# A change to a kernel

A Trainium2 kernel in Tile. Each change is traced through the code before it is run; then its result is given, and at the end why.

## The inputs

From the reference program:

~~~python
kernel_name = 'mk_adj_preln_d4_adj_64_f64ac3'
~~~

The reference program's inputs, by name, type and shape:

~~~text
x: float32 [16, 1024, 64]
adj: float32 [16, 1024, 1024]
nodemask: bool [16, 1024]
L0_gnn_W1: float32 [64, 64]
L0_gnn_b1: float32 [64]
L0_gnn_W2: float32 [64, 64]
L0_gnn_b2: float32 [64]
L0_gnn_W_ih: float32 [192, 64]
L0_gnn_b_ih: float32 [192]
L0_gnn_W_hh: float32 [192, 64]
L0_gnn_b_hh: float32 [192]
L1_gnn_kernel: float32 [64, 64]
L2_gnn_W1: float32 [64, 128]
L2_gnn_b1: float32 [128]
L2_gnn_W2: float32 [128, 64]
L2_gnn_b2: float32 [64]
~~~

## The kernel

This version passes the check below. Parts that the changes do not touch are left out, as marked.

~~~python
from contextlib import ExitStack
import concourse.bass as bass
import concourse.tile as tile
from concourse import mybir
from concourse.bass import ds
from concourse.masks import make_identity
from concourse._compat import with_exitstack
F32 = mybir.dt.float32
F16 = mybir.dt.float16
BF16 = mybir.dt.bfloat16
I32 = mybir.dt.int32
U8 = mybir.dt.uint8
AF = mybir.ActivationFunctionType
ALU = mybir.AluOpType
AX = mybir.AxisListType
P = 128
EPS = 1e-5
STRIP = 1
DEPTH = 5
# ... lines 20 to 27 left out
CODE = 8388608.0
NBITS = 1024.0
HEAVY = (
# ... lines 31 to 35 left out
    (88, 40, 15, 16, 12, 15),
)
# ... lines 38 to 46 stand in the diff
for _ts, _k in LIGHT:
    for _t in _ts:
        OFFS[_t] = sum(k for ts, k in LIGHT for t in ts if t < _t)
NLIGHT = sum(k * len(ts) for ts, k in LIGHT)
SEG_A, SEG_B, SEG_C = 26, 14, 16
CODES = {t: 8 * r for t, r in ROUNDS.items()}
COFF = {t: sum(CODES[q] for q in CODES if q < t) for t in CODES}
NCODES = sum(CODES.values())
NCX = 5 + 2 * P
USED = {1: 13, 2: 10, 3: 9, 4: 7, 5: 6, 6: 5, 7: 4}
NETS = (
# ... lines 58 to 61 left out
def odd_even_layers(n_keys):
    n = 1
    while n < n_keys:
        n *= 2
    layers, p = [], 1
    while p < n:
# ... lines 68 to 108 left out
        out, before = [], [a[:] for a in alive]
# ... lines 110 to 157 left out
class Order:
# ... lines 159 to 174 left out
    def after(self, engine, x):
        return self.ready.get(x, 0.0) + (0.27 if engine == "P" else 0.1 if engine == "T" else 0.035)
# ... lines 177 to 222 left out
class Pool:
    def __init__(self, pool, order, bufs):
        self.pool, self.order, self.bufs = pool, order, bufs
    def tile(self, shape, dtype, name, tag=None, bufs=None):
        kw = {} if bufs is None else {"bufs": bufs}
        if tag is not None:
            kw["tag"] = tag
        x = self.pool.tile(shape, dtype, name=name, **kw)
        slots = self.order.slots.setdefault((id(self), tag or name), [])
        n = bufs or self.bufs
        if len(slots) >= n:
            self.order.follows[x.tensor.name] = slots[-n]
        slots.append(x.tensor.name)
        return x
# ... lines 237 to 250 left out
    def close(self, x):
        self.order.open.remove(x.tensor.name)
# ... lines 253 to 339 left out
):
    nc = tc.nc
    B, N, H = x.shape
    NT = N // P
# ... lines 344 to 346 left out
    const = ctx.enter_context(tc.tile_pool(name="const", bufs=1))
    dram = ctx.enter_context(tc.tile_pool(name="dram", bufs=1, space=bass.MemoryType.DRAM))
    ident = const.tile([P, P], F32, name="ident")
# ... lines 350 to 413 left out
    def bias(i):
# ... lines 415 to 419 left out
    def lists_for_all():
        order = Order()
        V, A, T = Engine(nc.vector, "V", order), Engine(nc.scalar, "A", order), Engine(nc.tensor, "T", order)
        G_, S_ = Engine(nc.gpsimd, "P", order), Engine(nc.sync, "S", order)
        def pool(name, bufs, **kw):
            return Pool(main.enter_context(tc.tile_pool(name=name, bufs=bufs, **kw)), order, bufs)
        lc, st = pool("lc", 1), pool("st", DEPTH)
        ap_, wp, qp = pool("ap", 1), pool("wp", 1), pool("qp", 1)
        ps1 = pool("ps1", 4, space=bass.MemoryType.PSUM)
        ps2 = pool("ps2", 2, space=bass.MemoryType.PSUM)
        def bank(dtype=F32):
            return ps1.take([P, 512 * 4 // mybir.dt.size(dtype)], dtype, "bank")
# ... lines 432 to 506 left out
        back23 = lc.tile([P, 1], F32, name="back23")
# ... lines 508 to 516 left out
        NW = NLIGHT + NTOP
        kid = lc.tile([P, NW], F32, name="kid")
        for ts, k in LIGHT:
            o = OFFS[ts[0]]
            nc.gpsimd.iota(
                kid[:, o : o + k * len(ts)].rearrange("p (a k) -> p a k", k=k), [[0, len(ts)], [1, k]],
                base=0, channel_multiplier=0, allow_small_or_imprecise_dtypes=True,
            )
        nc.gpsimd.iota(kid[:, NLIGHT:NW], [[1, NTOP]], base=0, channel_multiplier=0, allow_small_or_imprecise_dtypes=True)
        wts = lc.tile([P, 3], F32, name="wts")
        for i in range(3):
            nc.vector.memset(wts[:, i : i + 1], QWEIGHTS[i])
        cap = lc.tile([P, NT], F32, name="cap")
        row = lc.tile([P, 1], F32, name="row")
        nc.gpsimd.iota(row, [[1, 1]], base=0, channel_multiplier=1, allow_small_or_imprecise_dtypes=True)
        step = lc.tile([P, 1], F32, name="step")
        nc.vector.memset(cap[:, 0:1], float(HEAVY[0][5]))
        for c, e in zip(HEAVY, HEAVY[1:]):
            nc.vector.tensor_scalar(step, row, float(e[0]), float(e[5] - c[5]), ALU.is_ge, ALU.mult)
            nc.vector.tensor_add(cap[:, 0:1], cap[:, 0:1], step)
        for t in range(1, NT):
            nc.vector.memset(cap[:, t : t + 1], float(USED[t] - 1))
        endm = lc.tile([P, 32], F16, name="endm")
        nc.vector.memset(endm, 0.0)
# ... lines 541 to 553 stand in the diff
                "adjT": dram.tile([N, N], F32, name=f"adjT{i}"),
            }
            D.append(d)
# ... lines 557 to 562 stand in the diff
        net16, at16, _ = in_two_buffers((16,), (16,), NET16)
        assert len(set(at16)) == 1
        assert not any(any(at[: kept[0]]) for (_, kept, _), (_, at, _) in zip(NETS, nets))
        def rounds(n, dst, vals, scratch, parts=P):
            for r in range(n):
                V.max(dst[0:parts, 8 * r : 8 * r + 8], vals[0:parts])
                yield ("V",)
                if r < n - 1:
                    V.match_replace(
                        scratch[0:parts], dst[0:parts, 8 * r : 8 * r + 8], vals[0:parts], 0.0
                    )
                    vals = scratch
        def load(b, S):
            d = D[b % DEPTH]
            nm8 = ap_.tile([P, NT], U8, name="nm8", bufs=2)
            S_.dma_start(nm8, nodemask[b])
            S["nm8"] = nm8
            strip = None
            for t in range(NT):
                yield after(f"a{b}.{t}")
# ... lines 583 to 586 left out
                for m in range(0, NT, 4):
                    yield "T", a
                    pt = yield from bank()
# ... lines 590 to 608 left out
        def fetch(b, S):
# ... lines 610 to 613 left out
        def codes(b, S):
            S["cx"] = cx = ap_.tile([P, NT, NCX], F16, name="cx", bufs=2)
# ... lines 616 to 642 left out
        def ranks(b, S):
            yield after(f"code{b}")
            cx, deg = S["cx"], S["deg"]
# ... lines 646 to 649 left out
            V.tensor_copy(cx[:, :, 3], deg)
            V.tensor_copy(cx[:, :, 4], nm)
# ... lines 652 to 656 left out
            pdr = yield from bank(F16)
# ... lines 658 to 661 left out
            ps1.close(pdr)
# ... lines 663 to 666 left out
                    kb[:, t * P : (t + 1) * P], sel[:, t * P : (t + 1) * P], drT, start=True, stop=True
                )
            sg = ap_.tile([P, NT], F32, name="sg", bufs=2)
            for t in range(NT):
                yield "A", kb
                junk = ap_.tile([P, N], BF16, name="junk", tag="oc", bufs=2)
                A.activation(
                    junk, kb, AF.Sign, bias=nkey[:, t : t + 1], accum_out=sg[:, t : t + 1]
                )
            ps2.close(kb)
            yield "V", sg
            S["posi"] = posi = st.tile([P, NT], I32, name="posi")
# ... lines 679 to 681 left out
            if b:
                yield after(f"masked{b - 1}")
            S["oh"] = oh = ap_.tile([P, NT, N], F16, name="oh")
# ... lines 685 to 691 stand in the diff
                yield "T", oh, cx
                pb = yield from permuted(oh, cx, (r,), NCX)
                yield "A", pb
                A.activation(info[:, r, :], pb[:, 0:5], AF.Copy, scale=0.125)
                A.copy(k01[:, r, :], pb[:, 5 : 5 + P])
                A.activation(cnt[:, r, :], pb[:, 5 + P : NCX], AF.Copy, scale=0.125)
                ps1.close(pb)
        def permuted(oh, cx, rs, w):
            pb = yield from bank()
            for i, r in enumerate(rs):
                o = pb[:, i * w : (i + 1) * w]
                T.matmul(o, ckl, ckey[:, 0:w], start=True, stop=False)
                for t in range(NT):
                    T.matmul(
# ... lines 706 to 712 stand in the diff
            raw = I32
            yield "V", info
            inf = info[:, 0:2, :]
            half_i = ap_.tile([P, 2], I32, name="half_i", bufs=2)
# ... lines 717 to 746 left out
                    )
                    yield ("V",)
# ... lines 749 to 755 stand in the diff
                    )
            yield ("V",)
# ... lines 758 to 761 left out
            def of8(c):
                return c[:, None, :].to_broadcast([P, 4, 8])
            def of4(v):
                return v[:, :, None].to_broadcast([P, 4, 8])
            y4 = ap_.tile([P, 4, 8], F32, name="y4", bufs=2)
            V.tensor_tensor(y4.bitcast(raw), of4(at4[:, 2]).bitcast(raw), of8(dpow).bitcast(raw), ALU.bitwise_and)
# ... lines 768 to 773 left out
            c4 = ap_.tile([P, 4, 8], F32, name="c4", bufs=2)
            V.tensor_tensor_scan(
                c4.rearrange("p a k -> p (a k)"), first8.rearrange("p a k -> p (a k)"),
# ... lines 777 to 779 left out
            V.tensor_tensor(c4, c4, of4(r4), ALU.is_equal)
            yield ("V",)
            V.tensor_mul(c4, c4, f4)
            yield ("V",)
            V.tensor_mul(y4, y4, c4)
            yield ("V",)
            cut = ap_.tile([P, 4], F32, name="cut", bufs=2)
            V.reduce_max(cut, y4, AX.X)
            yield ("V",)
            V.tensor_mul(c4, c4, of8(neg8))
            yield ("V",)
# ... lines 791 to 798 stand in the diff
                yield ("V",)
            pbs = []
            for i in range(2):
                q = yield from bank()
                pbs.append(q)
                T.matmul(q, ckl, cmask, start=True, stop=False)
            for t in range(2):
                for i in range(2):
                    yield ("V",)
                    oc = ap_.tile([P, N], F16, name="oc", bufs=2)
                    V.tensor_scalar(oc, iota1, cut[:, 2 * t + i : 2 * t + i + 1], None, ALU.is_equal)
                    yield "T", oc, E
                    for n in range(NT):
                        T.matmul(
                            pbs[n // 4][:, n % 4 * P : (n % 4 + 1) * P], oc[:, n * P : (n + 1) * P], E[:, t, :],
# ... lines 814 to 838 stand in the diff
                pb = yield from permuted(oh, cx, rs, w)
                yield "A", pb
                v = pb[:, 0 : len(rs) * w].rearrange("p (r c) -> p r c", c=w)
                A.copy(keys[:, rs[0] : rs[-1] + 1, :], v[:, :, 5:w])
                if rs[0]:
                    A.activation(info[:, rs[0] : rs[-1] + 1, :], v[:, :, 0:5], AF.Copy, scale=0.125)
                ps1.close(pb)
                if rs[0] == 0:
                    yield "V", keys, own
                    k2 = keys[:, 0:2, :]
                    V.tensor_tensor(k2.bitcast(raw), k2.bitcast(raw), own.bitcast(raw), ALU.bitwise_and)
                    yield ("V",)
# ... lines 851 to 870 stand in the diff
            yield ("V",)
            fl = ap_.tile([P, 10], F32, name="fl", bufs=2)
# ... lines 873 to 878 stand in the diff
            mh = ap_.tile([P, 256], F32, name="mh", tag="mk", bufs=1)
            yield from rounds(4, KH, ch, mh)
# ... lines 881 to 883 left out
            yield "V", sg2
            V.tensor_tensor(
                sg2.bitcast(raw), sg2.bitcast(raw),
                spow[:, :, None].to_broadcast([P, 2, P]).bitcast(raw), ALU.bitwise_and,
            )
            yield ("V",)
# ... lines 890 to 895 stand in the diff
            LB = ap_.tile([P, SEG_C], F16, name="LB", bufs=2)
            mra = ap_.tile([P, P], F16, name="mra", bufs=2)
            yield from rounds(2, LB, sc[:, 1, :], mra)
            yield "S", LB
            S_.dma_start(d["cl"][0:8, :].rearrange("r (s k) -> (r s) k", s=8), LA[64:128, 0:SEG_C])
            S_.dma_start(d["cl"][8:16, :].rearrange("r (s k) -> (r s) k", s=8), LB[0:64])
            cl = ap_.tile([16, 8 * SEG_C], F16, name="cl", bufs=2)
            yield "S", d["cl"]
            S_.dma_start(cl, d["cl"][:, :])
            cs = ap_.tile([P, 3], F32, name="cs", bufs=2)
            for i, v in enumerate((LA, LB, LH)):
                ja = ap_.tile([P, 32], F16, name="ja", bufs=1)
# ... lines 908 to 918 stand in the diff
                T.matmul(pl[:, 0:1], bsel[:, i, :], c16[:, i : i + 1], start=i == 0, stop=i == 1)
            m0 = ap_.tile([P, 1], F32, name="m0", bufs=2)
# ... lines 921 to 923 left out
            ps1.close(pl)
            cd = ap_.tile([P, 8 * NCODES], F32, name="cd", bufs=1)
            yield from decoded(cd, KL, NCODES)
# ... lines 927 to 929 left out
            yield from rounds(7, LC, cl, mrc, 16)
# ... lines 931 to 933 left out
            V.reduce_max(fl[:, 8:9], fe, AX.X)
# ... lines 935 to 937 left out
            base = 0
            for ci, (r0, nr, k, _, _, _) in enumerate(HEAVY):
                o = d["idx"][:, base : base + nr // 2 * k].rearrange("h (a k) -> a h k", k=k)
# ... lines 941 to 986 left out
            ps1.close(pih)
# ... lines 988 to 991 left out
            mx = ap_.tile([P, NW], F32, name="mx")
            for ts, k in LIGHT:
                o, n = OFFS[ts[0]], len(ts)
                g = mm[:, ts[0] : ts[-1] + 1]
                V.reduce_sum(g, nz[:, o : o + k * n].rearrange("p (a k) -> p a k", k=k), AX.X)
                yield ("V",)
                V.tensor_copy(
                    mx[:, o : o + k * n].rearrange("p (a k) -> p a k", k=k), g[:, :, None].to_broadcast([P, n, k])
# ... lines 1000 to 1003 left out
            V.reduce_max(flags[:, b : b + 1], fl, AX.X)
            yield ("V",)
            V.tensor_copy(mx[:, NLIGHT:NW], m0.to_broadcast([P, NTOP]))
# ... lines 1007 to 1013 stand in the diff
            A.activation(u, u, AF.Abs)
            for i in range(3):
                A.activation(
                    u[:, i, :], u[:, i, :], AF.Relu, bias=wts[:, i : i + 1], scale=-QWEIGHTS[i]
                )
            yield "V", u
            V.tensor_add(u[:, 0, :], u[:, 0, :], u[:, 1, :])
            yield ("V",)
# ... lines 1022 to 1037 stand in the diff
            V.reduce_sum(s, X, AX.X)
            V.tensor_scalar(s, s, -1.0 / H, None, ALU.mult)
            xc = wp.tile([P, NT, H], F32, name="ln_xc", tag="t2" + who, bufs=2)
            V.tensor_add(xc, X, over_h(s))
# ... lines 1042 to 1046 left out
            V.reduce_sum(v, sq, AX.X)
            yield "A", v
            A.activation(v, v, AF.Sqrt, bias=eps, scale=1.0 / H)
            yield "V", v
            V.reciprocal(v, v)
            if h is None:
# ... lines 1053 to 1057 left out
        def transposed(h, dst):
            for i in range(NH):
                yield "T", h
                pt = yield from bank()
# ... lines 1062 to 1066 left out
        def back(srcT):
            yield "T", srcT
            pa = yield from bank()
# ... lines 1070 to 1079 left out
            order.stages.insert(0, [f"stream{b}.{k}", tiles(), "S", (), None])
            return ams
        def propagated(b, h, k, ams, own=False):
# ... lines 1083 to 1085 left out
            for m in range(NT):
# ... lines 1087 to 1089 left out
                for i in range(NH):
                    sl = slice(i * 512, (i + 1) * 512)
                    T.matmul(
                        pm[i][0:nf], h[:, m, :], am[:, sl], start=(m == 0), stop=(m == NT - 1 and not own)
                    )
                wp.close(am)
            if own:
                for m in range(NT):
                    o = pm[m // 4][0:H, m % 4 * P : (m % 4 + 1) * P]
                    T.matmul(o, h[:, m, :], ident, start=False, stop=(m % 4 == 3))
            return big
        def evicted(pm, dst, func=AF.Copy, bias=0.0):
            for i in range(NH):
                q = pm[i] if isinstance(pm, list) else pm[:, i * 512 : (i + 1) * 512]
                yield "A", q
                A.activation(dst[:, i * 512 : (i + 1) * 512], q[0 : dst.shape[0], :], func, bias=bias)
                if isinstance(pm, list):
                    ps1.close(q)
            if not isinstance(pm, list):
                ps2.close(pm)
        def product(w, xT):
            pm = []
            for i in range(NH):
                q = yield from bank()
                T.matmul(q[0 : w.shape[1]], w, xT[:, i * 512 : (i + 1) * 512], start=True, stop=True)
# ... lines 1115 to 1121 stand in the diff
            yield from transposed(h, cat[0:H, :])
            yield "T", cat
# ... lines 1124 to 1127 left out
            p2 = yield from bank()
            T.matmul(p2, *bias(0), start=True, stop=False)
# ... lines 1130 to 1135 left out
            ps1.close(p2)
            pm = yield from propagated(b, m2x, 0, ams)
            yield "A", pm
            A.copy(m1T[H : H + 1, :], pm[H : H + 1, :])
            yield from evicted(pm, cat[H:P], AF.Relu)
            yield "T", m1T
            pr = yield from bank()
# ... lines 1143 to 1195 left out
            pa = yield from back(g1[0:H])
# ... lines 1197 to 1211 left out
        def gather_heavy(b, S):
# ... lines 1213 to 1215 left out
            S["hb"] = hb = [qp.tile([P, NSLOT], F32, name="hb0", bufs=2), None]
            base = 0
# ... lines 1218 to 1228 left out
            for c in range(NCOL + late):
# ... lines 1230 to 1238 left out
                if c % 4 == 0:
                    pt = yield from bank()
# ... lines 1241 to 1268 left out
        if True:
# ... lines 1270 to 1274 left out
            def merges(bufs, cur, width, p, unit, low=0):
                src, dst = bufs[cur], bufs[1 - cur]
# ... lines 1277 to 1314 left out
                while k >= 1:
                    src, dst = bufs[cur], bufs[1 - cur]
# ... lines 1317 to 1325 left out
        def network(plan, view, each=2):
            k = 0
            for step in plan:
                if step is None:
                    yield ("V",)
                    continue
                op, bi, bj, ob, i, dist, stp, nr, ln, c = step
                o = i if op == "min" else i + dist
                V.tensor_tensor(
                    view(ob, o, stp, nr, ln, c), view(bi, i, stp, nr, ln, c), view(bj, i + dist, stp, nr, ln, c),
# ... lines 1336 to 1338 left out
                if k % each == 0:
                    yield ("V",)
# ... lines 1341 to 1349 stand in the diff
                v = hb[bf]
                ap = [list(q) for q in v.ap]
                return bass.AP(
                    tensor=v.tensor, offset=v.offset + first,
                    ap=[ap[0], [16, NSLOT // 16], [stp, nr], [1, ln]],
# ... lines 1355 to 1357 left out
            ends = {16: cur}
            while p < 256:
                ns = [(n, c[3] == 2 * p and 2 * c[4] <= c[3]) for n, c in zip(sizes, HEAVY) if c[3] >= 2 * p]
                low = sum(n for n, half in ns if half)
# ... lines 1362 to 1386 stand in the diff
            ts, fills = NETS[g][0], nets[g][2]
            for q in range(len(ts)):
                for k, _, _, ln in strided_runs(sorted(k for f, k, t in fills if f == bf and t == q)):
                    A.copy(
                        x.rearrange("p (k w) -> p k w", w=len(ts) * H)[:, k : k + ln, q * H : (q + 1) * H],
                        pad[:, 0:H][:, None, :].to_broadcast([P, ln, H]),
                    )
        def gather_light(b, S, g):
            ts = NETS[g][0]
            n, width = USED[ts[0]], len(ts) * H
            S["s", g] = s = qp.tile([P, n * width], F32, name=f"s{g}", bufs=LIGHTBUFS[g])
            far(s, g, 0)
            yield "P", D[b % DEPTH]["tab"], S["idxL"]
            keys = s.rearrange("p (k w) -> p k w", w=width)
            for q, t in enumerate(ts):
                at = slice(q * H, (q + 1) * H)
                for j in range(USED[t]):
                    gather(b, keys[:, j, at], S["idxL"][:, OFFS[t] + j : OFFS[t] + j + 1])
                    yield ("P",)
        def sort_light(b, S, g):
            ts, kept, _ = NETS[g]
            n, width = USED[ts[0]], len(ts) * H
            plan = nets[g][0]
            bufs = [S["s", g], qp.tile([P, n * width], F32, name=f"o{g}", tag="other")]
            far(bufs[1], g, 1)
            def view(bf, first, stp, nr, ln, c):
                v = bufs[bf]
                ap = [list(q) for q in v.ap]
                inner = [[1, ln * width]] if c == len(ts) else [[width, ln], [1, c * H]]
                return bass.AP(
                    tensor=v.tensor, offset=v.offset + first * width, ap=[ap[0], [stp * width, nr]] + inner
                )
            yield from network(plan, view)
        def sum_light(b, S, g):
            d = D[b % DEPTH]
            ts, kept, _ = NETS[g]
            width = len(ts) * H
            keys = S["s", g].rearrange("p (k w) -> p k w", w=width)
            for k in range(kept[0]):
                yield "A", S["s", g], S["wl"]
                for q, t in enumerate(ts):
# ... lines 1428 to 1452 stand in the diff
            nm, rs = S["nm"], S["rs"]
            X = wp.tile([P, NT, H], F32, name="Xr")
            S_.dma_start(X, d["x1"].rearrange("(t p) h -> p t h", p=P))
            h2 = wp.tile([P, NT, H], F32, name="h2r")
            S_.dma_start(h2, d["tab"][1 : N + 1, :].rearrange("(t p) h -> p t h", p=P))
# ... lines 1458 to 1488 left out
            pa = yield from back(g3[0:H])
# ... lines 1490 to 1497 left out
            V.tensor_add(res, X, u3)
            yield "S", res
            S_.dma_start(out[b].rearrange("(t p) h -> p t h", p=P), res)
        def after(*names):
            return lambda: all(n in order.done for n in names)
        def loads(b, S):
            if b:
                yield after(f"load{b - 1}")
            if b >= DEPTH:
                yield after(f"rear{b - DEPTH}")
            yield from load(b, S)
        def fetching(b, S):
            if b:
                yield after(f"fetch{b - 1}")
            yield from fetch(b, S)
        def coding(b, S):
            if b:
                yield after(f"code{b - 1}")
            if b >= 2:
                yield after(f"masked{b - 2}")
# ... lines 1518 to 1527 stand in the diff
        def middle(b, S):
            if b:
                yield after(f"mid{b - 1}")
            yield after(f"load{b}")
            yield from dense01(b, S)
        def gathers(b, S):
            yield after(f"list{b}", f"mid{b}")
# ... lines 1535 to 1541 stand in the diff
                if b >= LIGHTBUFS[g]:
                    yield after(f"sum{b - LIGHTBUFS[g]}.{g}")
                yield from gather_light(b, S, g)
                yield f"gl{b}.{g}"
        def sorts(b, S):
            if b:
                yield after(f"sort{b - 1}")
            yield after(f"gh{b}")
# ... lines 1550 to 1558 stand in the diff
                yield from sum_light(b, S, g)
                yield f"sum{b}.{g}"
# ... lines 1561 to 1576 stand in the diff
        pf = ps1.tile([P, 512], F32, "bank", tag="bank0", bufs=1)
        nc.vector.tensor_scalar(flags, flags, 0.0, None, ALU.is_gt)
# ... lines 1579 to 1581 left out
        nc.vector.reduce_sum(tot, pf[0:1, 0:B], AX.X)
# ... lines 1583 to 1585 left out
    flag_d = dram.tile([B, 1], I32, name="flag_d")
    nc.sync.dma_start(flag_d.rearrange("b o -> o b"), flag_i[:, 0:B])
    state = ctx.enter_context(tc.tile_pool(name="state", bufs=1))
    ones_n = state.tile([P, N], BF16, name="ones_n")
    nc.vector.memset(ones_n, 1.0)
    ps1 = ctx.enter_context(tc.tile_pool(name="ps1", bufs=2, space=bass.MemoryType.PSUM))
    ps2 = ctx.enter_context(tc.tile_pool(name="ps2", bufs=3, space=bass.MemoryType.PSUM))
    def bank(dtype=F32):
        return ps1.tile([P, 512 * 4 // mybir.dt.size(dtype)], dtype, name="bank", tag="bank")
# ... lines 1595 to 1598 left out
    def one_graph(b):
        X = state.tile([P, NT, H], F32, name="X")
# ... lines 1601 to 1609 left out
        with tc.tile_pool(name="mask", bufs=1) as mp:
            nb = mp.tile([P, NT, N], BF16, name="nb")
            rank = mp.tile([P, NT, N], F16, name="rank")
            for t in range(NT):
# ... lines 1614 to 1617 left out
                pt = bank2()
# ... lines 1619 to 1638 left out
            cut = mp.tile([P, 2, NT], F32, name="cut")
# ... lines 1640 to 1674 left out
        with tc.tile_pool(name="work", bufs=1) as wp:
# ... lines 1676 to 1690 left out
            def transposed(h, dst):
                pt = bank2()
# ... lines 1693 to 1695 left out
            def aggregate(src):
                pa = bank()
# ... lines 1698 to 1766 left out
            pa = aggregate(tr)
# ... lines 1768 to 1777 left out
            while k <= N:
                j = k // 2
                while j >= 1:
                    src, dst = srt
                    if k == N and j == 1:
                        dst = last[:, 1 : N + 1]
# ... lines 1784 to 1805 left out
            with tc.tile_pool(name="chan", bufs=2) as cp:
# ... lines 1807 to 1855 left out
            pa = aggregate(h)
# ... lines 1857 to 1873 left out
_OUT = ((16, 1024, 64), "float32")
# ... lines 1875 to 1879 left out
):
# ... lines 1881 to 1905 left out
    for name, v in ins.items():
        v = _np.ascontiguousarray(v)
        arrays[f"in_{name}_dram"] = v
        args.append(nc.dram_tensor(f"in_{name}_dram", v.shape, mybir.dt.from_np(v.dtype), kind="ExternalInput").ap())
    args.append(nc.dram_tensor("out_dram", _OUT[0], mybir.dt.from_np(_np.dtype(_OUT[1])), kind="ExternalOutput").ap())
# ... lines 1911 to 1914 left out
~~~

## The check

Each version is built for the chip and then run in the instruction-level simulator with its race detector on. The run must end, and the outputs must be finite and agree with the reference within bounds. A version can fail by a data race, a semaphore race, a deadlock, NaN or inf, wrong values, a read of memory that it has not written, or a refusal by the build. The simulator fills memory that was never written with NaN and refuses most reads of bytes that still belong to an earlier tile. Tile gives a tile its slot at its first write; tiles of one tag take their slots in the order in which the code first writes them, while other ready work may be reordered; a deadlock over slots is found when the kernel is built.

## Change 1, to the kernel above

~~~diff
--- before.py
+++ after.py
@@ -38,9 +38,14 @@
 NLIST = sum(c[1] // 2 * c[2] for c in HEAVY)
 NFLAT = -(-NLIST // P) * P
 NSLOT = sum(c[1] // 2 * c[3] for c in HEAVY)
-NKEEP = sum(c[1] // 2 * c[4] for c in HEAVY)
 NCOL = NFLAT // P
 NTOP = max(c[4] for c in HEAVY)
+PLACES = [s // 2 if 2 * q <= s else s for _, _, _, s, q, _ in HEAVY]
+CHUNKS = []
+for _c, (_q, (_, _nr, _, _, _, _)) in enumerate(zip(PLACES, HEAVY)):
+    _n, _f = _nr // 2, P // _q
+    CHUNKS += [(_c, _a, min(_f, _n - _a)) for _a in range(0, _n, _f)]
+NCHUNK = len(CHUNKS)
 LIGHT = (((1,), 16), ((2, 3), 10), ((4, 5, 6, 7), 8))
 ROUNDS = {1: 2, 2: 2, 3: 1, 4: 1, 5: 1, 6: 1, 7: 1}
 OFFS = {}
@@ -541,13 +546,26 @@
         nc.vector.memset(endm[0:32, SEG_A : SEG_A + 1], 1.0)
         nc.vector.memset(endm[32:64, SEG_B : SEG_B + 1], 1.0)
         nc.vector.memset(endm[64:128, SEG_C - 1 : SEG_C], 1.0)
+        marks = {}
+        for q in sorted(set(PLACES)):
+            marks[q] = mark = lc.tile([P, 2 * H], F32, name=f"mark{q}")
+            nc.vector.memset(mark, 1.0)
+            for sign, off in ((1, 0), (-1, q - 1)):
+                nc.gpsimd.affine_select(
+                    out=mark, in_=mark, pattern=[[-sign * q, 2 * H]], compare_op=ALU.is_ge, fill=0.0,
+                    base=sign * q * H + off, channel_multiplier=sign,
+                )
+        def mark(k):
+            c, a, _ = CHUNKS[k]
+            pair = HEAVY[c][0] // 2 + a
+            return marks[PLACES[c]][:, H - pair : 2 * H - pair]
         D = []
         for i in range(DEPTH):
             d = {
                 "seg": dram.tile([32, P], F32, name=f"seg{i}"),
                 "cl": dram.tile([16, 8 * SEG_C], F16, name=f"cl{i}"),
                 "idx": dram.tile([2, NFLAT], F16, name=f"idx{i}"),
-                "wd": dram.tile([2, NKEEP], BF16, name=f"wd{i}"),
+                "wd": dram.tile([2, NCHUNK, P], F32, name=f"wd{i}"),
                 "tab": dram.tile([N + 1, H], F32, name=f"tab{i}"),
                 "agg": dram.tile([N, H], F32, name=f"agg{i}"),
                 "x1": dram.tile([N, H], F32, name=f"x1{i}"),
@@ -557,6 +575,9 @@
         fill_weights(wp)
         for d in D:
             nc.gpsimd.dma_start(d["tab"][0:1, :], pad[0:1, 0:H])
+            c, _, f = CHUNKS[-1]
+            if f * PLACES[c] < P:
+                nc.gpsimd.dma_start(d["wd"][:, NCHUNK - 1, f * PLACES[c] : P], marks[P][0:2, 0 : P - f * PLACES[c]])
             if NFLAT > NLIST:
                 nc.gpsimd.dma_start(d["idx"][:, NLIST:NFLAT], endm[96:98, 0 : NFLAT - NLIST])
         nets = [in_two_buffers([USED[t] for t in ts], kept, moves) for ts, kept, moves in NETS]
@@ -685,7 +706,7 @@
             for t in range(NT):
                 yield ("V",)
                 V.tensor_scalar(oh[:, t, :], iota1, pos1[:, t : t + 1], 8.0, ALU.is_equal, ALU.mult)
-            S["info"] = info = ap_.tile([P, NT, 5], F32, name="info", bufs=2)
+            S["info"] = info = ap_.tile([P, NT, 5], F32, name="info", bufs=3)
             S["cnt"] = cnt = ap_.tile([P, 2, P], F16, name="cnt", bufs=2)
             S["k01"] = k01 = ap_.tile([P, 2, P], F32, name="k01", bufs=1)
             for r in range(2):
@@ -706,7 +727,7 @@
                         o, oh[:, t, r * P : (r + 1) * P], cx[:, t, 0:w], start=False, stop=t == NT - 1
                     )
             return pb
-        def lists(b, S):
+        def cuts(b, S):
             d = D[b % DEPTH]
             yield after(f"rank{b}")
             info, k01, cnt, oh, cx = S["info"], S["k01"], S["cnt"], S["oh"], S["cx"]
@@ -749,7 +770,7 @@
             yield "V", k01
             for t in range(2):
                 for i in range(2):
-                    jk = ap_.tile([P, P], F32, name="jk", tag="mk")
+                    jk = ap_.tile([P, P], F32, name="jk")
                     V.scalar_tensor_tensor(
                         jk, iota_o, at[:, 0, t, i : i + 1], k01[:, t, :], ALU.is_equal, ALU.mult,
                         accum_out=at[:, 2, t, i : i + 1],
@@ -791,8 +812,6 @@
             bit = ap_.tile([P, 4], F32, name="bit", bufs=2)
             V.reduce_sum(bit, c4, AX.X)
             yield ("V",)
-            codes = ap_.tile([P, NT, P], F32, name="codes", tag="keys")
-            A.activation(codes, cx[:, :, 5 : 5 + P], AF.Copy, bias=CODE)
             E = ap_.tile([P, 2, P], F16, name="E", bufs=2)
             for t in range(2):
                 V.tensor_scalar(E[:, t, :], iota_o, info[:, t, 1:2], info[:, t, 2:3], ALU.is_equal, ALU.mult)
@@ -814,25 +833,27 @@
                             start=False, stop=t == i == 1 and n % 4 == 3,
                         )
             for i in range(2):
+                c4 = cx[:, 4 * i : 4 * i + 4, 5 : 5 + P]
+                codes = ap_.tile([P, 4, P], F32, name="codes")
+                A.activation(codes, c4, AF.Copy, bias=CODE)
                 yield "V", pbs[i], codes
-                ci = codes[:, 4 * i : 4 * i + 4, :].rearrange("p n o -> p (n o)")
+                ci = codes.rearrange("p n o -> p (n o)")
                 V.tensor_tensor(ci.bitcast(raw), ci.bitcast(raw), pbs[i].bitcast(raw), ALU.bitwise_and)
-                yield ("V",)
                 ps1.close(pbs[i])
                 yield "A", codes
-                A.activation(
-                    cx[:, 4 * i : 4 * i + 4, 5 : 5 + P], codes[:, 4 * i : 4 * i + 4, :], AF.Identity, bias=back23
-                )
-            own = ap_.tile([P, 2, P], F32, name="own", tag="cd")
+                A.activation(c4, codes, AF.Identity, bias=back23)
+            own = ap_.tile([P, 2, P], F32, name="own")
             for t in range(2):
-                o0 = ap_.tile([P, P], F32, name="o0", tag="mk")
+                o0 = ap_.tile([P, P], F32, name="o0", tag="jk")
                 V.tensor_scalar(own[:, t], iota_o, at[:, 0, t, 0:1], bit[:, 2 * t : 2 * t + 1], ALU.is_equal, ALU.mult)
                 yield ("V",)
                 V.tensor_scalar(o0, iota_o, at[:, 0, t, 1:2], bit[:, 2 * t + 1 : 2 * t + 2], ALU.is_equal, ALU.mult)
                 yield ("V",)
                 V.scalar_tensor_tensor(own[:, t], own[:, t], CODE + 256.0 * NBITS - 1.0, o0, ALU.add, ALU.add)
                 yield ("V",)
-            keys = ap_.tile([P, NT, P], F32, name="keys")
+            if b:
+                yield after(f"keyed{b - 1}")
+            S["keys"] = keys = ap_.tile([P, NT, P], F32, name="keys")
             w = 5 + P
             for rs in ((0, 1), (2, 3, 4), (5, 6, 7)):
                 yield "T", oh, cx
@@ -851,20 +872,23 @@
                     V.scalar_tensor_tensor(keys[:, 0, :], E[:, 0, :], -8.0, keys[:, 0, :], ALU.mult, ALU.add)
                     yield "S", keys
                     S_.dma_start(d["seg"][:, :], keys[0:32, 0, :])
-                    sg2 = ap_.tile([P, 2, P], F32, name="sg2", bufs=1)
+                    S["sg2"] = sg2 = ap_.tile([P, 2, P], F32, name="sg2", bufs=1)
                     yield "S", d["seg"]
                     for g in range(2):
                         S_.dma_start(
                             sg2[:, g, :], d["seg"][16 * g : 16 * g + 16, None, :].to_broadcast([16, 8, P])
                         )
             yield f"masked{b}"
+        def lists(b, S):
+            d = D[b % DEPTH]
+            info, keys, sg2, raw = S["info"], S["keys"], S["sg2"], I32
             def decoded(dst, codes, n):
-                y = ap_.tile([P, n, 8], F32, name="y", tag="y")
+                y = dst.rearrange("p (n k) -> p n k", k=8)
                 k = codes[:, :, None].to_broadcast([P, n, 8])
                 p8, c8 = (c[:, None, :].to_broadcast([P, n, 8]) for c in (dpow, dcol))
                 V.tensor_tensor(y.bitcast(raw), k.bitcast(raw), p8.bitcast(raw), ALU.bitwise_and)
                 yield ("V",)
-                V.tensor_sub(dst.rearrange("p (n k) -> p n k", k=8), y, c8)
+                V.tensor_sub(y, y, c8)
                 yield ("V",)
             LF = ap_.tile([P, NLIGHT + 1], F32, name="LF", bufs=1)
             V.memset(LF, 0.0)
@@ -873,6 +897,11 @@
             KH = ap_.tile([P, 32], F32, name="KH", bufs=1)
             mk = ap_.tile([P, P], F32, name="mk", bufs=1)
             yield from rounds(4, KH, keys[:, 0, :], mk)
+            KL = ap_.tile([P, NCODES], F32, name="KL", bufs=1)
+            for t in range(1, NT):
+                yield ("V",)
+                mk = ap_.tile([P, P], F32, name="mk", bufs=1)
+                yield from rounds(ROUNDS[t], KL[:, COFF[t] : COFF[t] + CODES[t]], keys[:, t, :], mk)
             ch = ap_.tile([P, 256], F32, name="ch", tag="cd", bufs=1)
             yield from decoded(ch, KH, 32)
             KH = ap_.tile([P, 32], F32, name="KH", bufs=1)
@@ -890,6 +919,7 @@
             sc = ap_.tile([P, 2, P], F16, name="sc", bufs=1)
             V.tensor_scalar(sc, sg2, scol[:, 0:1], 0.0, ALU.subtract, ALU.max)
             yield ("V",)
+            yield f"keyed{b}"
             LA = ap_.tile([P, 32], F16, name="LA", bufs=2)
             mra = ap_.tile([P, P], F16, name="mra", bufs=2)
             yield from rounds(4, LA, sc[:, 0, :], mra)
@@ -908,11 +938,6 @@
                 A.activation(ja[:, 0 : v.shape[1]], v, AF.Sign, accum_out=cs[:, i : i + 1])
             c16 = ap_.tile([P, 2], F16, name="c16", bufs=2)
             A.copy(c16, cs[:, 0:2])
-            KL = ap_.tile([P, NCODES], F32, name="KL", bufs=1)
-            for t in range(1, NT):
-                yield ("V",)
-                mk = ap_.tile([P, P], F32, name="mk", bufs=1)
-                yield from rounds(ROUNDS[t], KL[:, COFF[t] : COFF[t] + CODES[t]], keys[:, t, :], mk)
             yield "T", c16
             pl = yield from bank()
             for i in range(2):
@@ -1007,7 +1032,7 @@
             yield ("V",)
             V.tensor_scalar(mx, mx, -1.0, None, ALU.add)
             yield ("V",)
-            u = ap_.tile([P, 3, NW], F32, name="u", tag="y")
+            u = ap_.tile([P, 3, NW], F32, name="u", tag="cd")
             for i in range(3):
                 V.scalar_tensor_tensor(u[:, i, :], mx, -TAUS[i], kid, ALU.mult, ALU.add)
             yield "A", u
@@ -1022,16 +1047,20 @@
             S["wl"] = wl = st.tile([P, NLIGHT], F32, name="wl")
             V.tensor_add(wl, u[:, 0, 0:NLIGHT], u[:, 2, 0:NLIGHT])
             yield ("V",)
-            w = ap_.tile([P, NTOP], BF16, name="w", bufs=2)
+            w = ap_.tile([P, NTOP], F32, name="w", bufs=1)
             V.tensor_add(w, u[:, 0, NLIGHT:NW], u[:, 2, NLIGHT:NW])
             yield "S", w
-            base = 0
-            for r0, nr, _, _, q, _ in HEAVY:
-                S_.dma_start(
-                    d["wd"][:, base : base + nr // 2 * q].rearrange("h (a k) -> a h k", k=q),
-                    w[r0 : r0 + nr, 0:q],
-                )
-                base += nr // 2 * q
+            k = 0
+            while k < NCHUNK:
+                c, a, f = CHUNKS[k]
+                n = sum(e[0] == c and e[2] == f for e in CHUNKS[k:])
+                r0, q = HEAVY[c][0] + 2 * a, PLACES[c]
+                for e in range(k, k + n):
+                    S_.dma_start(
+                        d["wd"][:, e, 0 : f * q].rearrange("h (a k) -> a h k", k=q),
+                        w[r0 + 2 * f * (e - k) : r0 + 2 * f * (e - k + 1), 0:q],
+                    )
+                k += n
         def layernorm_relu(X, h=None, who="m"):
             yield "V", X
             s = wp.tile([P, NT], F32, name="ln_s", bufs=2)
@@ -1115,7 +1144,7 @@
                 pm.append(q)
             return pm
         def dense01(b, S):
-            X = wp.tile([P, NT, H], F32, name="X", bufs=2)
+            X = wp.tile([P, NT, H], F32, name="X", bufs=1)
             S_.dma_start(X, x[b].rearrange("(t p) h -> p t h", p=P))
             h = yield from layernorm_relu(X)
             cat = wp.tile([P, N], F32, name="cat")
@@ -1341,9 +1370,8 @@
         def sort_heavy(b, S):
             d = D[b % DEPTH]
             hb = S["hb"]
-            wb = qp.tile([P, NKEEP], BF16, name="wb", bufs=1)
-            for i in range(2):
-                S_.dma_start(wb[i * H : (i + 1) * H, :], d["wd"][i : i + 1, :].to_broadcast([H, NKEEP]))
+            S["wr"] = wr = qp.tile([2 * NCHUNK, P], F32, name="wr")
+            S_.dma_start(wr, d["wd"].rearrange("h c p -> (h c) p"))
             hb[1] = qp.tile([P, NSLOT], F32, name="hb1", tag="other")
             sizes = [c[1] // 2 * c[3] for c in HEAVY]
             def view(bf, first, stp, nr, ln, _):
@@ -1362,25 +1390,60 @@
                 cur = yield from merges(hb, cur, sum(n for n, _ in ns) - low, p, 1, low)
                 p *= 2
                 ends[p] = cur
-            agh = qp.tile([P, 64], F32, name="agh", bufs=2)
-            base = pair = kept = 0
-            for (_, nr, _, s, q, _), n in zip(HEAVY, sizes):
-                st_ = s // 2 if 2 * q <= s else s
-                v = hb[ends[s]][:, base : base + nr // 2 * st_].rearrange("p (a s) -> p a s", s=st_)[:, :, 0:q]
-                wv = wb[:, kept : kept + nr // 2 * q].rearrange("p (a s) -> p a s", s=q)
-                V.tensor_mul(v, v, wv)
-                V.reduce_sum(agh[:, pair : pair + nr // 2], v, AX.X)
-                yield ("V",)
-                base += n
-                kept += nr // 2 * q
-                pair += nr // 2
-            yield "T", agh
+            yield f"sorted{b}"
+            S["ends"] = hb[0], hb[1], ends
+        def sum_heavy(b, S):
+            d = D[b % DEPTH]
+            yield after(f"heavy{b}")
+            h0, h1, ends = S["ends"]
+            wr = S["wr"]
+            yield "T", wr
             pa = yield from bank()
-            T.transpose(pa[0:64, 0:P], agh, ident)
+            T.transpose(pa[:, 0 : 2 * NCHUNK], wr, ident[0 : 2 * NCHUNK, 0 : 2 * NCHUNK])
             yield "A", pa
+            wt = qp.tile([P, 2 * NCHUNK], F32, name="wt", bufs=1)
+            A.copy(wt, pa[:, 0 : 2 * NCHUNK])
+            ps1.close(pa)
+            bases, base = [], 0
+            for _, nr, _, s, q, _ in HEAVY:
+                bases.append(base)
+                base += nr // 2 * s
+            po = None
+            for k0 in range(0, NCHUNK, 4):
+                ks = range(k0, min(k0 + 4, NCHUNK))
+                yield "T", h0, h1
+                pt = yield from bank()
+                for k in ks:
+                    c, a, f = CHUNKS[k]
+                    q = PLACES[c]
+                    v = (h0, h1)[ends[HEAVY[c][3]]][:, bases[c] + a * q : bases[c] + (a + f) * q]
+                    T.transpose(pt[0 : f * q, (k - k0) * P : (k - k0 + 1) * P], v, ident)
+                    if k == NCHUNK - 1:
+                        yield f"summed{b}"
+                yield "A", pt, wt
+                hw = qp.tile([P, 4, P], F32, name="hw", bufs=1)
+                for k in ks:
+                    n = CHUNKS[k][2] * PLACES[CHUNKS[k][0]]
+                    for i in range(2):
+                        o = slice(i * H, (i + 1) * H)
+                        A.activation(
+                            hw[0:n, k - k0, o], pt[0:n, (k - k0) * P + i * H : (k - k0) * P + (i + 1) * H],
+                            AF.Copy, scale=wt[0:n, i * NCHUNK + k : i * NCHUNK + k + 1],
+                        )
+                    yield ("A",)
+                ps1.close(pt)
+                yield "T", hw
+                if po is None:
+                    po = yield from bank()
+                for k in ks:
+                    n = CHUNKS[k][2] * PLACES[CHUNKS[k][0]]
+                    T.matmul(
+                        po[0:H, 0:P], mark(k)[0:n, :], hw[0:n, k - k0, :], start=k == 0, stop=k == NCHUNK - 1
+                    )
+            yield "A", po
             aghT = qp.tile([64, P], F32, name="aghT", bufs=1)
-            A.copy(aghT, pa[0:64, 0:P])
-            ps1.close(pa)
+            A.copy(aghT, po[0:64, 0:P])
+            ps1.close(po)
             yield "S", aghT
             S_.dma_start(d["agg"][0:P, :].rearrange("(a h) c -> a (h c)", h=2), aghT)
         def far(x, g, bf):
@@ -1428,25 +1491,31 @@
                     if k < kept[q]:
                         v = keys[:, k, q * H : (q + 1) * H]
                         A.activation(v, v, AF.Copy, scale=S["wl"][:, OFFS[t] + k : OFFS[t] + k + 1])
-            yield "V", S["s", g]
-            count = [sum(k < c for c in kept) for k in range(kept[0])]
-            m = kept[0]
-            while m > 1:
-                h = (m + 1) // 2
-                k = h
-                while k < m:
-                    e = k
-                    while e < m and count[e] == count[k]:
-                        e += 1
-                    o = keys[:, k - h : e - h, 0 : count[k] * H]
-                    V.tensor_add(o, o, keys[:, k:e, 0 : count[k] * H])
-                    k = e
-                m = h
-                yield ("V",)
-            yield "S", S["s", g]
+            po = yield from bank()
+            for q in range(len(ts)):
+                for k in range(kept[q]):
+                    if k % 4 == 0:
+                        yield "T", S["s", g]
+                    T.matmul(
+                        po[0:H, q * P : (q + 1) * P], keys[:, k, q * H : (q + 1) * H], ident,
+                        start=k == 0, stop=k == kept[q] - 1,
+                    )
+            yield "A", po
+            sT = S["s", g][0:H, 0 : len(ts) * P]
+            A.copy(sT, po[0:H, 0 : len(ts) * P])
+            ps1.close(po)
+            yield "T", sT
+            po = yield from bank()
+            for q in range(len(ts)):
+                T.transpose(po[:, q * H : (q + 1) * H], sT[:, q * P : (q + 1) * P], ident[0:H, 0:H])
+            yield "A", po
+            sN = S["s", g][:, len(ts) * P : len(ts) * P + width]
+            A.copy(sN, po[:, 0:width])
+            ps1.close(po)
+            yield "S", sN
             S_.dma_start(
                 d["agg"][ts[0] * P : (ts[-1] + 1) * P, :].rearrange("(t p) h -> p t h", p=P),
-                keys[:, 0, :].rearrange("p (t h) -> p t h", h=H),
+                sN.rearrange("p (t h) -> p t h", h=H),
             )
         def dense23(b, S):
             d = D[b % DEPTH]
@@ -1518,10 +1587,17 @@
             yield after(f"s{b}.0")
             yield from codes(b, S)
         def ranking(b, S):
+            if b >= 3:
+                yield after(f"list{b - 3}")
             if b:
                 yield after(f"rank{b - 1}")
             yield from ranks(b, S)
+        def cutting(b, S):
+            if b:
+                yield after(f"cut{b - 1}")
+            yield from cuts(b, S)
         def listing(b, S):
+            yield after(f"masked{b}")
             if b:
                 yield after(f"list{b - 1}")
             yield from lists(b, S)
@@ -1535,7 +1611,7 @@
             if b:
                 yield after(f"gath{b - 1}")
             if b >= 2:
-                yield after(f"heavy{b - 2}")
+                yield after(f"summed{b - 2}")
             yield from gather_heavy(b, S)
             yield f"gh{b}"
             for g in range(len(NETS)):
@@ -1550,9 +1626,13 @@
             yield from sort_heavy(b, S)
             yield f"heavy{b}"
             for g in range(len(NETS)):
-                yield after(f"gl{b}.{g}")
+                yield after(f"gl{b}.{g}", f"summed{b}")
                 yield from sort_light(b, S, g)
                 yield f"light{b}.{g}"
+        def sumh(b, S):
+            if b:
+                yield after(f"sumh{b - 1}")
+            yield from sum_heavy(b, S)
         def sums(b, S):
             for g in range(len(NETS)):
                 yield after(f"light{b}.{g}")
@@ -1561,16 +1641,16 @@
         def rear(b, S):
             if b:
                 yield after(f"rear{b - 1}")
-            yield after(f"heavy{b}", f"sums{b}")
+            yield after(f"sumh{b}", f"sums{b}")
             yield from dense23(b, S)
         for b in range(B):
             S = {}
             for name, stage in (
-                ("rear", rear), ("mid", middle), ("fetch", fetching), ("load", loads), ("code", coding), ("rank", ranking), ("list", listing),
-                ("gath", gathers), ("sort", sorts), ("sums", sums),
+                ("rear", rear), ("mid", middle), ("fetch", fetching), ("load", loads), ("code", coding), ("rank", ranking), ("cut", cutting), ("list", listing),
+                ("gath", gathers), ("sort", sorts), ("sumh", sumh), ("sums", sums),
             ):
                 order.add(f"{name}{b}", stage(b, S))
-        first = {"rear": 0, "sums": 0, "gath": 0, "conv": 1, "mid": 1, "list": 1, "rank": 1, "code": 1, "load": 2, "fetch": 2, "sort": 7}
+        first = {"rear": 0, "sums": 0, "sumh": 0, "gath": 0, "conv": 1, "mid": 1, "list": 1, "cut": 1, "rank": 1, "code": 1, "load": 2, "fetch": 2, "sort": 7}
         order.stages.sort(key=lambda q: first[q[0].rstrip("0123456789")])
         with tc.manual_schedule():
             order.run()
~~~

### Trace

1. The diff in order.
- Constants: NKEEP goes. PLACES, CHUNKS and NCHUNK arrive.
- Setup: `marks[q]` [P,128] tiles and `mark(k)`. `wd` becomes [2,NCHUNK,P] F32, with a one-time fill of its last chunk's tail.
- `info` goes to bufs 3. The old `lists` is split into `cuts` and `lists`.
- `jk`, `codes` and `own` get slots of their own. `codes` is now half size and made per `i`.
- `keys` and `sg2` pass through S, guarded by `keyed`.
- `decoded` works in its destination. The KL rounds move up. `u` takes tag "cd", `w` is F32, and `w` is stored chunk by chunk.
- X goes to bufs 1. `sort_heavy` loads `wr` and loses its weighting. `sum_heavy` applies the weights on ScalarE and sums on the PE.
- `sum_light` sums by matmul, then transposes back.
- Stages `cut` and `sumh` are new, with waits on `summed`, `sumh` and `list{b-3}`.

2. Chunks. The printed class (88,40,15,16,12,15) has 2*12 > 16, so its place count is 16, f = 8 and n = 20. That gives a = 0, 8, 16 with counts 8, 8, 4. The last chunk fills 4*16 = 64 of 128 places, and the setup DMA fills 64:128 from `marks[P][0:2, 0:64]`. The other classes are left out. A chunk of an earlier class below 128 places would leave a `wd` tail unwritten, and a PLACES without 128 would have no `marks[P]`. The printed lines decide neither.

3. Marks. For sign 1 the kept condition is p - q*j + 64q >= 0. For sign -1 it is -p + q*j - 64q + q - 1 >= 0. Together, j - 64 = p // q. `mark(k)` starts at column 64 - pair, so its column m is one where m = pair + p // q. First chunk: pair 0. Last chunk: pair 44 + 16 = 60, and p = 0..63 gives m = 60..63. In `marks[128]` the single column is 64, so columns 0:64 are zero and the tail fill is finite zeros.

4. Weight store. For the last class, k at its first chunk gives f = 8 and n = 2, so rows 88:104 and 104:120. The next turn has f = 4 and stores rows 120:128. Each source is 2f rows by q and each destination is f by 2 by q, so element counts agree. Does `w[..., 0:q]` fit, with q now PLACES and `w` only NTOP wide? For this class 16 is wanted. For a 128-place class NTOP must reach 128, and NTOP is the largest kept count in HEAVY, whose rows are left out. This stays open.

5. Slots between kept and placed. The old code read `[0:q]` of each run, while the new transpose reads all the places. Last class: slots 12..15 are part of the 16-wide sorted run in `ends[16]`. A halved class reads s/2 with the same st_ stride as before. Pad rows get weight zero, which is harmless if pad is finite. Its value is not printed, but it already goes through sorting as ordinary data.

6. `sum_heavy` shapes. `wr` is [2*NCHUNK,128] and transposes to 128 by 2*NCHUNK, with column i*NCHUNK+k matching "(h c) p". Data v is [128,f*q] and its transpose has at most 128 partitions and 128 columns. Four of them fill 512 fp32, one bank. ScalarE reads PSUM and writes SBUF with a [n,1] scale, which is legal. The matmul has K = n, M = 64, N = 128. Result row = pair and column = i*64+c, as `"(a h) c -> a (h c)"` wants. `hw[0:n]` is written before its matmul. `start` is only at k = 0 and `stop` only at the last. Transposes between those go to another bank, so `po`'s bits are untouched. The Trainium skill's PSUM page says a first matmul clears bits only in its own bank and quadrants.

7. `sum_light`. For g = 1, ts has 4 entries and `po[0:64, 0:512]` is one bank. Group q = 1 starts only after group q = 0 has ended, so its clear loses no sum: bits clear and data stays. sT takes 4*128 = 512 columns and sN 512:768. The tile has 7*256 = 1792. For g = 0 the need is 384 + 192 = 576 of 13*192 = 2496. Is sT written over keys still being read? The overlap lies inside one tile, and ScalarE also reads `po`, which is complete only after the last of those in-order matmuls. sN is disjoint from sT.

8. `hb1` and `wr` lifetimes. `hb1` shares tag "other", one slot, with `o0` and `o1`. `sum_heavy` still reads it after `heavy{b}`. The sort now has `yield after(f"gl{b}.{g}", f"summed{b}")` before `sort_light` makes its tile, and `summed` comes after the last transpose is issued. The next `wr` and `hb1` need `sort{b}`, later still. `hb0` has two slots and gathers wait for `summed{b-2}`. `summed{b}` needs only `heavy{b}` and banks, so no cycle of names appears.

9. `cuts` and `lists`. `keys` has one slot, and `cuts(b)` waits for `keyed{b-1}`. Before that yield, KH reads keys[:,0], the moved KL rounds read t = 1..7, and `sc` reads `sg2`. No printed read of either follows. `info` for b is read up to `list{b}`, and `ranks(b+3)` waits for `list{b}`, matching three slots. `k01` has one slot, but `ranks(b+1)` waits for `masked{b}`. `codes` for i = 1 comes after both uses of i = 0.

10. Names in `lists`: d, info, keys, sg2 and raw are rebound. Whether left-out lines use `cnt`, `at` or `of8` cannot be seen. The printed ones do not.

11. `decoded` in place: the AND writes dst, a yield follows, then the subtract is elementwise on identical addresses. `cd` is 8*72 = 576 floats. `u` then reuses the slot, and no printed line reads `cd` after `u`.

12. Banks. `sum_heavy` holds `po` while asking for `pt`. `cuts` and `product` also hold one and ask for one. With four ps1 banks, two or three such holders still leave one, but four would block. The code for `take` is left out. `sum_light` closes its first `po` before taking the second.

13. Space. Added: `codes` 2048, `own` 1024, `jk` 512, `hw` 2048, `wr` 512, the marks at 512 each, and the F32 `w`. Removed: an X slot of 2048, the `y` slot of at least 72*8*4 = 2304, `wb`, and two `agh` of 256. The total cannot be formed.

14. Weighing. The riskiest new access is `sum_heavy` reading `hb1` while the sort moves on, and `after(..., f"summed{b}")` closes it. Among what stays open are step 2's doubts, the width of `w` against PLACES, a space refusal, and a bank standstill, all resting on left-out lines. No printed line shows a fault, so a pass is the forecast, with a build refusal as the next likeliest outcome.

Verdict before the run: it passes the check (chance of passing: 69 in 100).

### Result

The version passed the check. It also gave the right result on a Trainium2 chip.

## Why change 1 passed

A near version produced NaN or inf:

~~~text
NonfiniteError: wd0_282 has 128 nan elements, 3.125%
~~~

From that version to this one:

~~~diff
--- before.py
+++ after.py
@@ -576,4 +576,7 @@
         for d in D:
             nc.gpsimd.dma_start(d["tab"][0:1, :], pad[0:1, 0:H])
+            c, _, f = CHUNKS[-1]
+            if f * PLACES[c] < P:
+                nc.gpsimd.dma_start(d["wd"][:, NCHUNK - 1, f * PLACES[c] : P], marks[P][0:2, 0 : P - f * PLACES[c]])
             if NFLAT > NLIST:
                 nc.gpsimd.dma_start(d["idx"][:, NLIST:NFLAT], endm[96:98, 0 : NFLAT - NLIST])
@@ -688,5 +691,5 @@
             for t in range(NT):
                 yield "A", kb
-                junk = ap_.tile([P, N], BF16, name="junk", tag="oc", bufs=1)
+                junk = ap_.tile([P, N], BF16, name="junk", tag="oc", bufs=2)
                 A.activation(
                     junk, kb, AF.Sign, bias=nkey[:, t : t + 1], accum_out=sg[:, t : t + 1]
@@ -822,5 +825,5 @@
                 for i in range(2):
                     yield ("V",)
-                    oc = ap_.tile([P, N], F16, name="oc", bufs=1)
+                    oc = ap_.tile([P, N], F16, name="oc", bufs=2)
                     V.tensor_scalar(oc, iota1, cut[:, 2 * t + i : 2 * t + i + 1], None, ALU.is_equal)
                     yield "T", oc, E
@@ -1142,5 +1145,5 @@
             return pm
         def dense01(b, S):
-            X = wp.tile([P, NT, H], F32, name="X", bufs=2)
+            X = wp.tile([P, NT, H], F32, name="X", bufs=1)
             S_.dma_start(X, x[b].rearrange("(t p) h -> p t h", p=P))
             h = yield from layernorm_relu(X)
~~~

The place most likely to break is the DRAM tile `wd`, shaped `[2, NCHUNK, P]`. The stores of `w` fill only `0 : f * q` of each chunk, while `S_.dma_start(wr, d["wd"].rearrange("h c p -> (h c) p"))` reads all 128 places. The last class has PLACES 16 and n = 20, so its last chunk has f = 4 and the stores cover 64 places. The other 64, in both halves, are never stored.

The near version lacked the one-time fill of `d["wd"][:, NCHUNK - 1, f * PLACES[c] : P]` from `marks[P]`. Its message reports 128 NaN elements, which is 2 * 64, and 3.125% makes the tile 4096 elements, so NCHUNK is 16. Since nothing beyond those 128 is NaN, every other chunk is filled completely.

The values would matter to the check: the load of `wr` reads the whole tile, and the message names its source, `wd0`, as holding NaN. The fill source is finite, because `marks[P]` is one only in column 64 and columns 0:64 are zero. No later store touches the tail, so filling each of the DEPTH buffers once is enough. The rule, that memory never written holds NaN, comes from the check's statement; the code gives the extent.

The trace in hindsight. The forecast was right. Step 2 found the deciding place, the 64 unwritten places and the fill at setup, and step 3 showed that the source is finite zeros. The recount found two slips, neither of which changes the forecast. Step 8 says that `summed{b}` needs only `heavy{b}` and banks, but `sumh` also waits for `sumh{b - 1}`; that is an earlier graph's stage, so there is still no cycle. Step 13 counts the F32 `w` as added space, but `w` went from two BF16 buffers to one F32 buffer, which is the same number of bytes; its list also omits the third `info` buffer and `wt`. The result settles step 2's doubts: 16 chunks with only the last one short, and a `marks[P]` that exists. It also settles the width of `w` in step 4, the bank standstill of step 12 and the space of step 13 for this build. Steps 2, 4, 5, 10, 12 and 13 rested partly on left-out lines.

To carry over. When a packed DRAM buffer is padded to full rows and then read whole, count the stored elements of the last partial chunk against the row, and find the line that writes a finite tail in every rotating copy.
